# Fused layer norm, causal multi-head attention and fp8 dense branch as a hand-synchronised five-engine kernel with ring buffers and split-bf16 scores

A Trainium2 kernel in raw Bass, reviewed for correctness before it was run.

## The reference

~~~python
import numpy as np
import jax
import jax.numpy as jnp
def _softmax(x, axis=-1):
    return jax.nn.softmax(x, axis=axis)
def _gelu(x):
    return jax.nn.gelu(x, approximate=True)
def _silu(x):
    return jax.nn.silu(x)
def _sigmoid(x):
    return jax.nn.sigmoid(x)
def _layernorm(x, axis=-1, eps=1e-05):
    m = jnp.mean(x, axis=axis, keepdims=True)
    v = jnp.var(x, axis=axis, keepdims=True)
    return (x - m) / jnp.sqrt(v + eps)
def _scatter_add(tgt, idx, src, axis=0):
    return tgt.at[idx].add(src)
def _segment_sum(src, seg, n):
    return jax.ops.segment_sum(src, seg, n)
kernel_name = 'mk_prb_d1_jaxref_r8_747e66'
def setup_inputs(seed: int=0):
    np.random.seed(seed)
    _w = jnp.asarray
    def _L0_attn_setup():
        import jax, jax.numpy as jnp
        import numpy as np
        D_MODEL = 128
        NUM_HEADS = 16
        D_K = D_MODEL // NUM_HEADS
        BATCH, SEQ = (2, 256)
        key = jax.random.key(seed)
        k = jax.random.split(key, 5)
        std = np.sqrt(2.0 / (D_MODEL + D_MODEL)).astype(np.float32)
        return {'x': jax.random.normal(k[0], (BATCH, SEQ, D_MODEL), dtype=jnp.float32), 'WQ': jax.random.normal(k[1], (D_MODEL, D_MODEL), dtype=jnp.float32) * std, 'WK': jax.random.normal(k[2], (D_MODEL, D_MODEL), dtype=jnp.float32) * std, 'WV': jax.random.normal(k[3], (D_MODEL, D_MODEL), dtype=jnp.float32) * std, 'WO': jax.random.normal(k[4], (D_MODEL, D_MODEL), dtype=jnp.float32) * std}
    _L0_attn_in = _L0_attn_setup()
    def _L0_ffn_setup():
        import jax, jax.numpy as jnp
        import numpy as np
        FEATURES = 128
        D_IN = 128
        def fp8_gemm_optimized(x, input_scale, kernel, kernel_scale):
            s_in = input_scale[0]
            s_k = kernel_scale[0]
            x_q = (x.astype(jnp.float32) / s_in).astype(jnp.float8_e4m3fn)
            k_q = (kernel.astype(jnp.float32) / s_k).astype(jnp.float8_e4m3fn)
            y = jnp.dot(x_q.astype(jnp.float32), k_q.astype(jnp.float32), preferred_element_type=jnp.float32)
            return y * (s_in * s_k)
        key = jax.random.key(seed)
        kx, kk, kb = jax.random.split(key, 3)
        x = jax.random.normal(kx, (4, 1024, D_IN), dtype=jnp.float32)
        limit = np.sqrt(6.0 / (D_IN + FEATURES)).astype(np.float32)
        kernel = jax.random.uniform(kk, (D_IN, FEATURES), dtype=jnp.float32, minval=-limit, maxval=limit).astype(jnp.bfloat16)
        input_scale = jnp.ones((1,), dtype=jnp.float32)
        kernel_scale = jnp.ones((1,), dtype=jnp.float32)
        bias = jnp.zeros((FEATURES,), dtype=jnp.bfloat16)
        return {'x': x, 'kernel': kernel, 'input_scale': input_scale, 'kernel_scale': kernel_scale, 'bias': bias}
    _L0_ffn_in = _L0_ffn_setup()
    _d = {'L0_attn_x': _L0_attn_in['x'], 'L0_attn_WQ': _L0_attn_in['WQ'], 'L0_attn_WK': _L0_attn_in['WK'], 'L0_attn_WV': _L0_attn_in['WV'], 'L0_attn_WO': _L0_attn_in['WO'], 'L0_ffn_kernel': _L0_ffn_in['kernel'], 'L0_ffn_input_scale': _L0_ffn_in['input_scale'], 'L0_ffn_kernel_scale': _L0_ffn_in['kernel_scale'], 'L0_ffn_bias': _L0_ffn_in['bias']}
    _x0 = _d['L0_attn_x']
    _d['L0_attn_x'] = jax.random.normal(jax.random.fold_in(jax.random.key(seed), 1), (2, 1024, 128), dtype=_x0.dtype)
    del _x0
    return _d
def reference(L0_attn_x, L0_attn_WQ, L0_attn_WK, L0_attn_WV, L0_attn_WO, L0_ffn_kernel, L0_ffn_input_scale, L0_ffn_kernel_scale, L0_ffn_bias):
    def _L0_attn_ref(x, WQ, WK, WV, WO):
        import jax, jax.numpy as jnp
        import numpy as np
        D_MODEL = 128
        NUM_HEADS = 16
        D_K = D_MODEL // NUM_HEADS
        BATCH, SEQ = (2, 256)
        B, S, E = x.shape
        mask = jnp.where(jnp.triu(jnp.ones((S, S), dtype=bool), k=1), -jnp.inf, 0.0).astype(x.dtype)
        def heads(W):
            return (x @ W).reshape(B, S, NUM_HEADS, D_K).transpose(0, 2, 1, 3)
        Q, K, V = (heads(WQ), heads(WK), heads(WV))
        score = jnp.einsum('bhqd,bhkd->bhqk', Q, K) / jnp.sqrt(jnp.asarray(D_K, x.dtype))
        score = score + mask
        score = score - jnp.max(score, axis=-1, keepdims=True)
        score = jnp.exp(score)
        score = score / jnp.sum(score, axis=-1, keepdims=True)
        out = jnp.einsum('bhqk,bhkd->bhqd', score, V)
        out = out.transpose(0, 2, 1, 3).reshape(B, S, E)
        return out @ WO
    def _L0_ffn_ref(x, kernel, input_scale, kernel_scale, bias):
        import jax, jax.numpy as jnp
        import numpy as np
        FEATURES = 128
        D_IN = 128
        def fp8_gemm_optimized(x, input_scale, kernel, kernel_scale):
            s_in = input_scale[0]
            s_k = kernel_scale[0]
            x_q = (x.astype(jnp.float32) / s_in).astype(jnp.float8_e4m3fn)
            k_q = (kernel.astype(jnp.float32) / s_k).astype(jnp.float8_e4m3fn)
            y = jnp.dot(x_q.astype(jnp.float32), k_q.astype(jnp.float32), preferred_element_type=jnp.float32)
            return y * (s_in * s_k)
        dtype = jnp.bfloat16
        x = x.astype(dtype)
        orig_shape = x.shape
        x2 = x.reshape(-1, x.shape[-1])
        y = fp8_gemm_optimized(x2, input_scale, kernel, kernel_scale)
        y = y.astype(dtype) + bias
        return y.reshape(orig_shape[:-1] + (FEATURES,))
    x = L0_attn_x
    xn = _layernorm(x, axis=-1)
    x = x + _L0_attn_ref(xn, L0_attn_WQ, L0_attn_WK, L0_attn_WV, L0_attn_WO) + _L0_ffn_ref(xn, L0_ffn_kernel, L0_ffn_input_scale, L0_ffn_kernel_scale, L0_ffn_bias)
    return x
_drawn_inputs = setup_inputs
def setup_inputs(seed=0):
    import zlib
    import numpy as np
    out = dict(_drawn_inputs(seed))
    spreads = {'L0_ffn_bias': (0.0, 0.1)}
    factors = {}
    for name, (base, spread) in spreads.items():
        noise = np.random.default_rng([zlib.crc32(name.encode()), seed]).standard_normal(out[name].shape)
        drawn = base * np.exp(spread * noise) if base else spread * noise
        out[name] = jnp.asarray(drawn.astype(out[name].dtype))
    for name, factor in factors.items():
        out[name] = (out[name] * factor).astype(out[name].dtype)
    return out
~~~

## The kernel

A first version; none has passed the check yet.

The kernel computes x plus attention(LN(x)) plus an fp8-quantised dense branch, for two batches of 1024 tokens and 16 heads of width 8. Q and K are split into three bf16 parts, so that one 72-row bf16 matmul gives near-fp32 scores. A first pass finds row maxima through a three-bank PSUM ring, and the negated maxima enter the second pass as extra contraction rows. Groups of four heads run in a two-slot pipeline with explicit semaphores, while GpSimd quantises the dense branch and the results are projected and summed at the end.

~~~python
import concourse.bass as bass
from concourse import mybir
from contextlib import ExitStack
fp32 = mybir.dt.float32
bf16 = mybir.dt.bfloat16
fp8 = mybir.dt.float8e4
u32 = mybir.dt.uint32
ALU = mybir.AluOpType
ACT = mybir.ActivationFunctionType
AX = mybir.AxisListType
B, S, D = 2, 1024, 128
H = 16
DK = D // H
J = 4
GB = H // J
NG = B * GB
T = S // 128
C = 512
NC = S // C
TC = C // 128
NP = 3
SPLIT_ROWS = NP * NP * DK
PAD_ROWS = 96
MAX_ROWS = PAD_ROWS + NP
VW = 32
MASKED = -3.0e38
EPS = 1e-5
SCALE = float(DK) ** -0.5
BF16_ONES = 1.0019378662109375
FP8_TOP = 240.0
OVERFLOW = 7.3e35
P_RING = 6
S_RING = 2
A_RING = 3
def score_steps():
    steps = []
    for c in range(NC):
        first = TC * c
        for kb in range(first + 1):
            for pair in range(2):
                steps.append((c, [(C * n, 2 * pair + n, kb, 0, C, kb == first) for n in range(2)]))
        for pair in range(2):
            steps.append((c, [p for n in range(2) for p in (
                (C * n, 2 * pair + n, first + 1, 128, 384, True),
                (C * n + 384, 2 * pair + n, first + 3, 384, 128, True))]))
        steps.append((c, [(256 * j, j, first + 2, 256, 256, True) for j in range(J)]))
    return steps
def max_units():
    units = []
    for pair in (0, 2):
        for j in (pair, pair + 1):
            units.append((0, [(0, j, 3, 0, 4, True)], [(0, 1, 512, j, 3, None)]))
        for j in (pair, pair + 1):
            units.append((0, [(0, j, 2, 0, 3, True), (384, j, 0, 0, 1, True)],
                          [(0, 1, 384, j, 2, None), (384, 1, 128, j, 0, None)]))
        units.append((0, [(0, pair, 1, 0, 2, True), (256, pair + 1, 1, 0, 2, True)],
                      [(0, 2, 256, pair, 1, None)]))
    for pair in (0, 2):
        for j in (pair, pair + 1):
            for i in range(4, 8):
                units.append((1, [(0, j, i, 0, 4, False)], [(0, 1, 512, j, i, 0)]))
            units.append((1, [(0, j, 7, 4, 4, True)], [(0, 1, 512, j, 7, 1)]))
            units.append((1, [(0, j, 6, 4, 3, True), (384, j, 4, 4, 1, True)],
                          [(0, 1, 384, j, 6, 1), (384, 1, 128, j, 4, 1)]))
        units.append((1, [(0, pair, 5, 4, 2, True), (256, pair + 1, 5, 4, 2, True)],
                      [(0, 2, 256, pair, 5, 1)]))
    return units
STEPS = score_steps()
NSTEP = len(STEPS)
UNITS = max_units()
N0 = sum(c == 0 for c, _, _ in UNITS)
TURN = "turn"
RING = UNITS[:N0 + 4] + [(TURN, 0)] + [*UNITS[N0 + 4:], (TURN, 1)]
RING_ADD = -len(RING) % A_RING
NR = len(RING) + RING_ADD
Q0_FREE = sum(c == 0 for c, _ in STEPS)
K0_FREE = Q0_FREE + 2 * TC
VALUES = {}
_s = 0
while _s < NSTEP:
    _n = 1 if _s + 1 == NSTEP or STEPS[_s + 1][0] != STEPS[_s][0] else 2
    VALUES[_s + _n - 1 + 2] = list(range(_s, _s + _n))
    _s += _n
O0_DONE = Q0_FREE - 1 + 2
TURN1_PLACE = NSTEP - 1
FIRST_PLACE = 3
PLACES = {}
for _n in range(len(RING) - 1):
    PLACES.setdefault(FIRST_PLACE + _n * (TURN1_PLACE - FIRST_PLACE) // (len(RING) - 1), []).append(_n)
PLACES.setdefault(TURN1_PLACE, []).append(len(RING) - 1)
def attention_kernel(nc, x, wq, wk, wv, wo, wf, s_in, s_k, bias, out):
    ctx = ExitStack()
    with ctx:
        def sb(name, shape, dt):
            return ctx.enter_context(nc.sbuf_tensor(name, shape, dt))
        def sem(name):
            return ctx.enter_context(nc.semaphore(name))
        parts_dram = nc.dram_tensor("parts_dram", (2, NG, NP, 32, S), bf16, kind="Internal").ap()
        raw_dram = nc.dram_tensor("raw_dram", (NG, 128, S), fp32, kind="Internal").ap()
        xs = sb("xs", [128, B * T, D], fp32)
        xn = sb("xn", [128, B * T, D], fp32)
        stats = sb("stats", [128, B * T, 6], fp32)
        moments = sb("moments", [128, B * T, 2], fp32)
        std = sb("std", [128, B * T], fp32)
        rstd = sb("rstd", [128, B * T], fp32)
        eps = sb("eps", [128, 1], fp32)
        w_sb = sb("w_sb", [128, 4, D], fp32)
        w_qk = sb("w_qk", [128, 2, D], fp32)
        wf_sb = sb("wf_sb", [128, D], bf16)
        bias_sb = sb("bias_sb", [128, D], bf16)
        scales = sb("scales", [128, 2], fp32)
        inverse = sb("inverse", [128, 2], fp32)
        half_inverse = sb("half_inverse", [128, 2], fp32)
        scale_both = sb("scale_both", [128, 1], fp32)
        identf = sb("identf", [128, 128], fp32)
        identb = sb("identb", [128, 128], bf16)
        mask_qk = sb("mask_qk", [128, 128], bf16)
        mask_kq = sb("mask_kq", [128, 128], bf16)
        xnT = sb("xnT", [128, B * S], fp32)
        xnTb = sb("xnTb", [128, B * S], bf16)
        parts = sb("parts", [128, 2, NP, B * S], bf16)
        rest = sb("rest", [128, 2, C], fp32)
        qk1 = sb("qk1", [128, 2, S], fp32)
        v_all = sb("v_all", [128, NG, T, 32], fp32)
        xq = sb("xq", [128, B * S], bf16)
        kq = sb("kq", [128, D], bf16)
        f_a = sb("f_a", [128, C], fp32)
        f_b = sb("f_b", [128, C], fp32)
        f_c = sb("f_c", [128, C], fp32)
        f8_big = sb("f8_big", [128, C], fp8)
        f8_small = sb("f8_small", [128, C], fp8)
        qr = sb("qr", [128, 2, NC, J, C], bf16)
        kr = sb("kr", [128, 2, NC, J, C], bf16)
        vr = sb("vr", [128, 2, T, J, VW], fp32)
        probs = sb("probs", [128, P_RING, 2 * C], fp32)
        part_max = sb("part_max", [128, J * TC, 2], fp32)
        neg_max = sb("neg_max", [128, NC, J * TC], fp32)
        max_rest = sb("max_rest", [J * TC, 128], fp32)
        max_parts = sb("max_parts", [J * TC, NC, NP, 128], bf16)
        raw_sb = sb("raw_sb", [128, NC, C], fp32)
        att = sb("att", [128, NC * B, C], fp32)
        sums = sb("sums", [128, NC * B, C], fp32)
        y_sb = sb("y_sb", [128, 2, TC, D], bf16)
        ffn = sb("ffn", [128, B * T, D], bf16)
        y_out = sb("y_out", [128, NC * B, TC, D], fp32)
        ps = ctx.enter_context(nc.psum_tensor("ps", [128, 8, C], fp32))
        ps_scores = ps[:, 0:4, :].rearrange("p (s b) c -> p s (b c)", s=S_RING)
        ps_max = ps[:, 4:7, :]
        ps_out = ps[:, 7, :]
        x_loaded = [sem(f"x_loaded{b}") for b in range(B)]
        w_loaded = sem("w_loaded")
        f_loaded = sem("f_loaded")
        w_turned = sem("w_turned")
        consts_zero = sem("consts_zero")
        consts = sem("consts")
        rows_set = sem("rows_set")
        norm = sem("norm")
        std_ready = sem("std_ready")
        eps_set = sem("eps_set")
        xn_ready = sem("xn_ready")
        turned = sem("turned")
        xnT_ready = sem("xnT_ready")
        q_ready = sem("q_ready")
        k_ready = sem("k_ready")
        v_ready = sem("v_ready")
        hi_ready = sem("hi_ready")
        v_copied = sem("v_copied")
        qk1_ready = sem("qk1_ready")
        prep_chain = sem("prep_chain")
        parts_ready = sem("parts_ready")
        parts1_chain = sem("parts1_chain")
        g0_stored = [sem(f"g0_stored{c}") for c in range(NC)]
        stored = sem("stored")
        stored1 = sem("stored1")
        rows_loaded = [[sem(f"rows_loaded{s}{c}") for c in range(NC)] for s in range(2)]
        v_slot_ready = sem("v_slot_ready")
        scores_ready = sem("scores_ready")
        probs_ready = sem("probs_ready")
        probs_free = sem("probs_free")
        out_ready = sem("out_ready")
        out_free = sem("out_free")
        raw_stored = [sem(f"raw_stored{c}") for c in range(NC)]
        bank_ready = sem("bank_ready")
        bank_free = sem("bank_free")
        max_ready = sem("max_ready")
        max_chain = sem("max_chain")
        max_split = sem("max_split")
        max_rows = [sem(f"max_rows{c}") for c in range(NC)]
        quantised = sem("quantised")
        ffn_chain = sem("ffn_chain")
        ffn_ready = sem("ffn_ready")
        ffn_scaled = sem("ffn_scaled")
        ffn_done = sem("ffn_done")
        att_loaded = [sem(f"att_loaded{n}") for n in range(NC * B)]
        att_ready = sem("att_ready")
        fin_chain = sem("fin_chain")
        y_ready = sem("y_ready")
        y_used = sem("y_used")
        y_out_ready = sem("y_out_ready")
        out_stored = sem("out_stored")
        block = ctx.enter_context(nc.Block())
        x_tiles = x.rearrange("b (t p) d -> b p t d", p=128)
        out_tiles = out.rearrange("b (t p) d -> b p t d", p=128)
        NLOOP = (NG - 2) // 2
        @block.sync
        def _(sp):
            for b in range(B):
                sp.dma_start(xs[:, b * T:(b + 1) * T, :], x_tiles[b]).then_inc(x_loaded[b], 16)
                if b == 0:
                    for n, w in enumerate((wq, wk, wv)):
                        sp.dma_start(w_sb[:, n, :], w).then_inc(w_loaded, 16)
            def load_rows(G, s, c, what):
                if "q" in what:
                    for r in range(NP):
                        sp.dma_start(qr[24 * r:24 * r + 24, s, c, :, :],
                                     parts_dram[0, G].rearrange("p (d j) t -> (p d) j t", j=J)[:, :, c * C:(c + 1) * C]
                                     ).then_inc(rows_loaded[s][c], 16)
                if "k" in what:
                    for r in range(NP):
                        for p in range(NP):
                            o = 24 * r + DK * p
                            sp.dma_start(kr[o:o + DK, s, c, :, :],
                                         parts_dram[1, G, r].rearrange("(d j) t -> d j t", j=J)[:, :, c * C:(c + 1) * C]
                                         ).then_inc(rows_loaded[s][c], 16)
            for c in range(NC):
                sp.wait_ge(parts_ready, c + 1)
                for t in range(2):
                    sp.dma_start(parts_dram[t, 0, :, :, c * C:(c + 1) * C].rearrange("p r t -> r p t"),
                                 parts[0:32, t, :, c * C:(c + 1) * C]).then_inc(g0_stored[c], 16)
            for c in range(NC):
                sp.wait_ge(g0_stored[c], 32)
                if c == 0:
                    sp.wait_ge(rows_set, 2)
                load_rows(0, 0, c, "qk")
            sp.wait_ge(stored, 16 * 2 * NC * (GB - 1))
            for c in range(NC):
                load_rows(1, 1, c, "qk")
            def store_raw(G, c, done):
                sp.wait_ge(out_free, done + 1)
                sp.dma_start(raw_dram[G, :, c * C:(c + 1) * C], raw_sb[:, c, :]).then_inc(raw_stored[c], 16)
            def store_max_rows(G, s, c):
                sp.wait_ge(max_split, NC * G + c + 1)
                for p in range(NP):
                    sp.dma_start(qr[PAD_ROWS + p:PAD_ROWS + p + 1, s, c, :, :].rearrange("a j t -> a (j t)"),
                                 max_parts[:, c, p, :]).then_inc(max_rows[c], 16)
            def group(G, s, loads, maxima):
                if maxima:
                    pass
                if loads:
                    sp.wait_ge(scores_ready, NSTEP * G + Q0_FREE)
                    load_rows(G + 2, s, 0, "q")
                store_raw(G, 0, NC * G + 1)
                if maxima:
                    store_max_rows(G + 1, 1 - s, 0)
                if loads:
                    sp.wait_ge(scores_ready, NSTEP * G + K0_FREE)
                    load_rows(G + 2, s, 0, "k")
                    sp.wait_ge(scores_ready, NSTEP * (G + 1))
                    load_rows(G + 2, s, 1, "qk")
                if maxima:
                    store_max_rows(G + 1, 1 - s, 1)
            def group_end(G):
                store_raw(G, 1, NC * G + 2)
            for c in range(NC):
                store_max_rows(0, 0, c)
            sp.wait_ge(stored1, 16 * 2 * GB)
            with sp.Fori(0, NLOOP) as it:
                for s in range(2):
                    group(2 * it + s, s, True, True)
                    group_end(2 * it + s)
            group(NG - 2, 0, False, True)
            group_end(NG - 2)
            def load_att(b, c):
                src = raw_dram[b * GB:(b + 1) * GB, :, c * C:(c + 1) * C].rearrange("g (j r) t -> (g j) r t", j=J)
                n = b * NC + c
                sp.dma_start(att[:, n, :], src[:, 0:DK, :]).then_inc(att_loaded[n], 16)
                sp.dma_start(sums[:, n, :], src[:, DK:2 * DK, :]).then_inc(att_loaded[n], 16)
            for c in range(NC):
                sp.wait_ge(raw_stored[c], 16 * (GB + 1))
                load_att(0, c)
            group(NG - 1, 1, False, False)
            sp.wait_ge(raw_stored[0], 16 * (NG + 1))
            load_att(1, 0)
            def store_out(n):
                sp.wait_ge(y_out_ready, n + 1)
                b, c = divmod(n, NC)
                sp.dma_start(out_tiles[b, :, c * TC:(c + 1) * TC, :], y_out[:, n, :, :]).then_inc(out_stored, 16)
            store_out(0)
            store_out(1)
            group_end(NG - 1)
            sp.wait_ge(raw_stored[1], 16 * (NG + 1))
            load_att(1, 1)
            store_out(2)
            store_out(3)
            sp.wait_ge(out_stored, 16 * NC * B)
        @block.gpsimd
        def _(pool):
            pool.memset(identf[:], 0.0).then_inc(consts_zero, 1)
            pool.memset(identb[:], 0.0).then_inc(consts_zero, 1)
            pool.memset(mask_qk[:], 0.0).then_inc(consts_zero, 1)
            pool.memset(mask_kq[:], 0.0).then_inc(consts_zero, 1)
            pool.wait_ge(consts_zero, 4)
            for m in (identf, identb):
                pool.affine_select(out=m[:], in_=m[:], compare_op=ALU.not_equal, fill=1.0, base=0,
                                   pattern=[[-1, 128]], channel_multiplier=1).then_inc(consts, 1)
            pool.affine_select(out=mask_qk[:], in_=mask_qk[:], compare_op=ALU.is_ge, fill=MASKED, base=0,
                               pattern=[[-1, 128]], channel_multiplier=1).then_inc(consts, 1)
            pool.affine_select(out=mask_kq[:], in_=mask_kq[:], compare_op=ALU.is_ge, fill=MASKED, base=0,
                               pattern=[[1, 128]], channel_multiplier=-1).then_inc(consts, 1)
            pool.memset(qr[64:PAD_ROWS].rearrange("p s c j t -> p (s c j t)").bitcast(u32), 0).then_inc(rows_set, 1)
            pool.memset(vr[:], 1.0).then_inc(rows_set, 1)
            for n, w in enumerate((s_in, s_k)):
                pool.dma_start(scales[:, n:n + 1], w.rearrange("(a n) -> a n", a=1).broadcast_to([128, 1])).then_inc(f_loaded, 16)
            pool.dma_start(bias_sb[:], bias.rearrange("(a n) -> a n", a=1).broadcast_to([128, D])).then_inc(f_loaded, 16)
            pool.dma_start(wf_sb[:], wf).then_inc(f_loaded, 16)
            pool.dma_start(w_sb[:, 3, :], wo).then_inc(f_loaded, 16)
            for c in range(NC):
                pool.wait_ge(parts_ready, c + 1)
                for t in range(2):
                    for g in range(1, GB):
                        pool.dma_start(parts_dram[t, g, :, :, c * C:(c + 1) * C].rearrange("p r t -> r p t"),
                                       parts[32 * g:32 * g + 32, t, :, c * C:(c + 1) * C]).then_inc(stored, 16)
            def copy_v(G, s):
                pool.tensor_copy(vr[:, s, :, :, 0:DK],
                                 v_all[:, G, :, :].rearrange("p t (j d) -> p t j d", j=J)).then_inc(v_slot_ready, 1)
            pool.wait_ge(v_copied, 2)
            pool.wait_ge(rows_set, 3)
            copy_v(0, 0)
            copy_v(1, 1)
            done = 0
            for t in range(2):
                pool.wait_ge(qk1_ready, 2 * t + 2)
                src = qk1[:, t, :]
                to = [parts[:, t, p, S:2 * S] for p in range(NP)]
                for step in range(4):
                    if step == 0:
                        ins = pool.tensor_copy(to[0], src)
                    elif step == 1:
                        ins = pool.tensor_tensor(src, src, to[0], ALU.subtract)
                    elif step == 2:
                        ins = pool.tensor_copy(to[1], src)
                    else:
                        ins = pool.tensor_tensor(to[2], src, to[1], ALU.subtract)
                    done += 1
                    ins.then_inc(parts1_chain, 1)
                    pool.wait_ge(parts1_chain, done)
                for g in range(GB):
                    pool.dma_start(parts_dram[t, GB + g].rearrange("p r t -> r p t"),
                                   parts[32 * g:32 * g + 32, t, :, S:2 * S]).then_inc(stored1, 16)
            pool.wait_ge(f_loaded, 16 * 5)
            pool.wait_ge(norm, 3)
            pool.wait_ge(xnT_ready, B * NC)
            pool.tensor_copy(xnTb[:], xnT[:]).then_inc(ffn_chain, 1)
            pool.wait_ge(ffn_chain, 1)
            done = 1
            work = [(wf_sb[:, :], kq[:, :], 1)] + [
                (xnTb[:, n * C:(n + 1) * C], xq[:, n * C:(n + 1) * C], 0) for n in range(B * NC)]
            count = 0
            for src, dst, n in work:
                w = src.shape[1]
                a, bb, cc, big, small = f_a[:, 0:w], f_b[:, 0:w], f_c[:, 0:w], f8_big[:, 0:w], f8_small[:, 0:w]
                for ins in (
                    lambda: pool.tensor_scalar(a, src, half_inverse[:, n:n + 1], FP8_TOP, ALU.mult, ALU.min),
                    lambda: pool.tensor_scalar(a, a, -FP8_TOP, None, ALU.max),
                    lambda: pool.tensor_copy(big, a, saturate=False),
                    lambda: pool.tensor_copy(cc, big),
                    lambda: pool.tensor_scalar(bb, cc, -0.5, 0.5, ALU.max, ALU.min),
                    lambda: pool.tensor_tensor(cc, cc, bb, ALU.subtract),
                    lambda: pool.tensor_scalar(cc, cc, 2.0, None, ALU.mult),
                    lambda: pool.tensor_scalar(a, src, inverse[:, n:n + 1], 1.0, ALU.mult, ALU.min),
                    lambda: pool.tensor_scalar(a, a, -1.0, None, ALU.max),
                    lambda: pool.tensor_copy(small, a, saturate=False),
                    lambda: pool.tensor_tensor(cc, cc, small, ALU.add),
                    lambda: pool.tensor_scalar(a, cc, OVERFLOW, None, ALU.mult),
                    lambda: pool.tensor_tensor(bb, a, a, ALU.subtract),
                ):
                    ins().then_inc(ffn_chain, 1)
                    done += 1
                    pool.wait_ge(ffn_chain, done)
                pool.tensor_tensor(dst, cc, bb, ALU.add).then_inc(quantised, 1)
                count += 1
                pool.wait_ge(quantised, count)
            def next_v(G, s):
                pool.wait_ge(probs_free, NSTEP * (G + 1) + P_RING)
                copy_v(G + 2, s)
            with pool.Fori(0, NLOOP) as it:
                for s in range(2):
                    next_v(2 * it + s, s)
            for n in range(B * NC):
                pool.wait_ge(ffn_scaled, n + 1)
                pool.tensor_tensor(ffn[:, n * TC:(n + 1) * TC, :], y_sb[:, n % 2, :, :],
                                   bias_sb[:, :].unsqueeze(1).broadcast_to([128, TC, D]), ALU.add).then_inc(ffn_done, 1)
        @block.scalar
        def _(act):
            act.wait_ge(w_loaded, 48)
            for n in range(2):
                act.activation(w_qk[:, n, :].rearrange("p (g d j) -> p g d j", g=GB, j=J),
                               w_sb[:, n, :].rearrange("p (g j d) -> p g d j", g=GB, j=J), ACT.Copy).then_inc(w_turned, 1)
            for b in range(B):
                act.wait_ge(norm, b + 1)
                act.wait_ge(eps_set, 1)
                act.activation(std[:, b * T:(b + 1) * T], moments[:, b * T:(b + 1) * T, 1], ACT.Sqrt,
                               bias=eps[:, 0:1]).then_inc(std_ready, 1)
                for c in range(NC):
                    n = b * NC + c
                    act.wait_ge(turned, n + 1)
                    act.activation(xnT[:, n * C:(n + 1) * C], ps[:, n, :], ACT.Copy).then_inc(xnT_ready, 1)
                for c in range(NC):
                    n = b * NC + c
                    bq, bk, bv = PREP_BANKS[n]
                    if b == 0:
                        act.wait_ge(q_ready, n + 1)
                        act.activation(parts[:, 0, 0, n * C:(n + 1) * C], ps[:, bq, :], ACT.Copy).then_inc(hi_ready, 1)
                        act.wait_ge(k_ready, n + 1)
                        act.activation(parts[:, 1, 0, n * C:(n + 1) * C], ps[:, bk, :], ACT.Copy).then_inc(hi_ready, 1)
                    else:
                        act.wait_ge(q_ready, n + 1)
                        act.activation(qk1[:, 0, c * C:(c + 1) * C], ps[:, bq, :], ACT.Copy).then_inc(qk1_ready, 1)
                        act.wait_ge(k_ready, n + 1)
                        act.activation(qk1[:, 1, c * C:(c + 1) * C], ps[:, bk, :], ACT.Copy).then_inc(qk1_ready, 1)
                    act.wait_ge(v_ready, n + 1)
                    act.activation(
                        v_all[:, b * GB:(b + 1) * GB, c * TC:(c + 1) * TC, :],
                        ps[:, bv, :].rearrange("p (t g e) -> p g t e", t=TC, g=GB), ACT.Copy).then_inc(v_copied, 1)
            def exp_step(G, n, step):
                act.wait_ge(scores_ready, n + 1)
                act.wait_ge(probs_free, n + 1)
                act.activation(probs[:, step % P_RING, :], ps_scores[:, step % S_RING, :], ACT.Exp,
                               scale=SCALE).then_inc(probs_ready, 1)
            def copy_out(G, c):
                act.wait_ge(out_ready, NC * G + c + 1)
                act.wait_ge(raw_stored[c], 16 * (G + 1))
                act.activation(raw_sb[:, c, :], ps_out, ACT.Copy).then_inc(out_free, 1)
            def group(G, last=False):
                for step in range(2, NSTEP):
                    exp_step(G, NSTEP * G + step, step)
                    if step == O0_DONE:
                        copy_out(G, 0)
                if not last:
                    for step in range(2):
                        exp_step(G, NSTEP * (G + 1) + step, step)
                    copy_out(G, 1)
            act.sem_inc(probs_free, P_RING)
            act.sem_inc(out_free, 1)
            act.sem_inc(raw_stored[0], 16)
            act.sem_inc(raw_stored[1], 16)
            for step in range(2):
                exp_step(0, step, step)
            with act.Fori(0, NLOOP) as it:
                for s in range(2):
                    group(2 * it + s)
            group(NG - 2)
            for step in range(2, 7):
                exp_step(NG - 1, NSTEP * (NG - 1) + step, step)
            copy_out(NG - 1, 0)
            for step in range(7, NSTEP):
                exp_step(NG - 1, NSTEP * (NG - 1) + step, step)
                n = step - 7
                if n < B * NC:
                    act.wait_ge(ffn_ready, n + 1)
                    if n >= 2:
                        act.wait_ge(ffn_done, n - 1)
                    act.activation(y_sb[:, n % 2, :, :], ps_max[:, 0, :].rearrange("p (t d) -> p t d", d=D),
                                   ACT.Copy, scale=scale_both[:, 0:1]).then_inc(ffn_scaled, 1)
            copy_out(NG - 1, 1)
        @block.vector
        def _(dve):
            dve.memset(eps[:], EPS).then_inc(eps_set, 1)
            dve.memset(kr[64:128].rearrange("p s c j t -> p (s c j t)").bitcast(fp32), BF16_ONES).then_inc(rows_set, 1)
            chain = 0
            def link(ins):
                nonlocal chain
                chain += 1
                ins.then_inc(prep_chain, 1)
                dve.wait_ge(prep_chain, chain)
            def layer_norm(b):
                dve.wait_ge(x_loaded[b], 16)
                tiles = range(b * T, (b + 1) * T)
                for n in tiles:
                    last = dve.bn_stats(stats[:, n, :], xs[:, n, :])
                link(last)
                for n in tiles:
                    last = dve.bn_aggr(moments[:, n, :], stats[:, n, :])
                last.then_inc(norm, 1)
                dve.wait_ge(std_ready, b + 1)
                link(dve.reciprocal(rstd[:, b * T:(b + 1) * T], std[:, b * T:(b + 1) * T]))
                for n in tiles:
                    dve.tensor_scalar(xn[:, n, :], xs[:, n, :], moments[:, n, 0:1], rstd[:, n:n + 1],
                                      ALU.subtract, ALU.mult).then_inc(xn_ready, 1)
            def split(c):
                for t in range(2):
                    bank = PREP_BANKS[c][t]
                    cols = slice(c * C, (c + 1) * C)
                    dve.wait_ge(hi_ready, 2 * c + t + 1)
                    link(dve.tensor_tensor(rest[:, t, :], ps[:, bank, :], parts[:, t, 0, cols], ALU.subtract))
                    link(dve.tensor_copy(parts[:, t, 1, cols], rest[:, t, :]))
                    last = dve.tensor_tensor(parts[:, t, 2, cols], rest[:, t, :], parts[:, t, 1, cols], ALU.subtract)
                    if t == 0:
                        link(last)
                    else:
                        last.then_inc(parts_ready, 1)
            layer_norm(0)
            for c in range(NC):
                split(c)
            layer_norm(1)
            dve.wait_ge(f_loaded, 16 * 5)
            link(dve.reciprocal(inverse[:], scales[:]))
            link(dve.tensor_scalar(half_inverse[:], inverse[:], 0.5, None, ALU.mult))
            dve.tensor_tensor(scale_both[:], scales[:, 0:1], scales[:, 1:2], ALU.mult).then_inc(norm, 1)
            CHAIN = 2 * 4 + 1
            def maxima(G):
                links = 0
                def linked(ins):
                    nonlocal links
                    links += 1
                    ins.then_inc(max_chain, 1)
                    dve.wait_ge(max_chain, CHAIN * G + links)
                for n, unit in enumerate(RING):
                    dve.wait_ge(bank_ready, NR * G + n + 1)
                    bank = ps_max[:, n % A_RING, :]
                    if unit[0] == TURN:
                        c = unit[1]
                        rows = bank[0:J * TC, 0:128]
                        if not (isinstance(G, int) and G == 0):
                            dve.wait_ge(max_rows[c], 16 * NP * G)
                        to = [max_parts[:, c, p, :] for p in range(NP)]
                        linked(dve.tensor_copy(to[0], rows))
                        ins = dve.tensor_tensor(max_rest[:], rows, to[0], ALU.subtract)
                        linked(ins)
                        dve.sem_inc(bank_free, 1 + (RING_ADD if n == len(RING) - 1 else 0))
                        linked(dve.tensor_copy(to[1], max_rest[:]))
                        linked(dve.tensor_tensor(to[2], max_rest[:], to[1], ALU.subtract))
                        dve.sem_inc(max_split, 1)
                        continue
                    c, _, reductions = unit
                    for col, segs, length, j, i, part in reductions:
                        src = bank[:, col:col + segs * length].rearrange("p (a b) -> p a b", a=segs)
                        at = J * 0 + j * TC + i % TC
                        end = at + TC * (segs - 1) + 1
                        if part is None:
                            last = dve.tensor_reduce(neg_max[:, 0, at:end:TC], src, AX.X, ALU.max, negate=True)
                        else:
                            last = dve.tensor_reduce(part_max[:, at:end:TC, part], src, AX.X, ALU.max)
                    last.then_inc(bank_free, 1)
                    if n == N0 - 1:
                        dve.wait_ge(bank_free, NR * G + n + 1 + A_RING)
                        dve.sem_inc(max_ready, 1)
                    if n == len(RING) - 2:
                        dve.wait_ge(bank_free, NR * G + n + 1 + A_RING)
                        linked(dve.tensor_reduce(neg_max[:, 1, :], part_max[:], AX.X, ALU.max, negate=True))
                        dve.sem_inc(max_ready, 1)
            dve.sem_inc(bank_free, A_RING)
            maxima(0)
            with dve.Fori(0, NLOOP) as it:
                for s in range(2):
                    maxima(2 * it + s + 1)
            maxima(NG - 1)
            fin = 0
            def fin_link(ins):
                nonlocal fin
                fin += 1
                ins.then_inc(fin_chain, 1)
                dve.wait_ge(fin_chain, fin)
            def finish_att(n):
                dve.wait_ge(att_loaded[n], 32)
                fin_link(dve.reciprocal(sums[:, n, :], sums[:, n, :]))
                dve.tensor_tensor(att[:, n, :], att[:, n, :], sums[:, n, :], ALU.mult).then_inc(att_ready, 1)
            def finish_out(n):
                dve.wait_ge(y_ready, n + 1)
                tiles = slice(n * TC, (n + 1) * TC)
                ins = dve.tensor_tensor(y_out[:, n, :, :], ps_max[:, 1 + n % 2, :].rearrange("p (t d) -> p t d", d=D),
                                        xs[:, tiles, :], ALU.add)
                ins.then_inc(y_used, 1)
                dve.wait_ge(y_used, n + 1)
                dve.wait_ge(ffn_done, n + 1)
                dve.tensor_tensor(y_out[:, n, :, :], y_out[:, n, :, :], ffn[:, tiles, :], ALU.add).then_inc(y_out_ready, 1)
            finish_att(0)
            finish_att(1)
            finish_out(0)
            finish_out(1)
            finish_att(2)
            finish_out(2)
            finish_att(3)
            finish_out(3)
        @block.tensor
        def _(pe):
            pe.wait_ge(consts, 4)
            pe.wait_ge(w_loaded, 48)
            pe.wait_ge(w_turned, 2)
            for b in range(B):
                for c in range(NC):
                    n = b * NC + c
                    for i in range(TC):
                        pe.wait_ge(xn_ready, n * TC + i + 1)
                        last = pe.transpose(ps[:, n, i * 128:(i + 1) * 128], xn[:, n * TC + i, :], identf[:])
                    last.then_inc(turned, 1)
                for c in range(NC):
                    n = b * NC + c
                    bq, bk, bv = PREP_BANKS[n]
                    pe.wait_ge(xnT_ready, n + 1)
                    if n >= 2:
                        if n == 2:
                            pe.wait_ge(parts_ready, 1)
                            pe.wait_ge(v_copied, 1)
                        if n == 3:
                            pe.wait_ge(parts_ready, 2)
                            pe.wait_ge(v_copied, 2)
                    moving = xnT[:, n * C:(n + 1) * C]
                    pe.matmul(ps[:, bq, :], w_qk[:, 0, :], moving, start=True, stop=True).then_inc(q_ready, 1)
                    pe.matmul(ps[:, bk, :], w_qk[:, 1, :], moving, start=True, stop=True).then_inc(k_ready, 1)
                    for i in range(TC):
                        last = pe.matmul(ps[:, bv, i * 128:(i + 1) * 128], xnT[:, (n * TC + i) * 128:(n * TC + i + 1) * 128],
                                         w_sb[:, 2, :], start=True, stop=True)
                    last.then_inc(v_ready, 1)
            def ring_unit(G, s, n):
                unit = RING[n]
                bank = ps_max[:, n % A_RING, :]
                if unit[0] == TURN:
                    c = unit[1]
                    pe.wait_ge(max_ready, NC * G + c + 1)
                    pe.wait_ge(bank_free, NR * G + n + 1)
                    pe.transpose(bank[0:J * TC, 0:128], neg_max[:, c, :], identf[:]).then_inc(
                        bank_ready, 1 + (RING_ADD if n == len(RING) - 1 else 0))
                    return
                c, pieces, _ = unit
                if n == 0 or n == N0:
                    half = G // 2 if isinstance(G, int) else None
                pe.wait_ge(bank_free, NR * G + n + 1)
                for col, j, i, k0, nk, diag in pieces:
                    width = nk * 128
                    q0 = (i % TC) * 128
                    last = pe.matmul(bank[:, col:col + width], qr[0:PAD_ROWS, s, i // TC, j, q0:q0 + 128],
                                     kr[0:PAD_ROWS, s, k0 // TC, j, (k0 % TC) * 128:(k0 % TC) * 128 + width],
                                     start=True, stop=not diag)
                    if diag:
                        last = pe.matmul(bank[:, col + width - 128:col + width], identb[:], mask_qk[:],
                                         start=False, stop=True)
                last.then_inc(bank_ready, 1)
            def pass_a(G, s, turn, ns):
                for n in ns:
                    if n == 0:
                        pe.wait_ge(rows_loaded[s][0], 16 * 12 * (turn + 1))
                    if n == N0:
                        pe.wait_ge(rows_loaded[s][1], 16 * 12 * (turn + 1))
                    ring_unit(G, s, n)
            def scores(G, s, n, step):
                c, pieces = STEPS[step]
                if step == 0 or step == Q0_FREE:
                    pe.wait_ge(max_rows[c], 16 * NP * (G + 1))
                if not (isinstance(n, int) and n < S_RING):
                    pe.wait_ge(probs_ready, n + 1 - S_RING)
                for col, j, kb, q0, width, diag in pieces:
                    to = ps_scores[:, step % S_RING, :]
                    last = pe.matmul(to[:, col:col + width],
                                     kr[0:MAX_ROWS, s, kb // TC, j, (kb % TC) * 128:(kb % TC) * 128 + 128],
                                     qr[0:MAX_ROWS, s, c, j, q0:q0 + width], start=True, stop=not diag)
                    if diag:
                        last = pe.matmul(to[:, col:col + 128], identb[:], mask_kq[:], start=False, stop=True)
                last.then_inc(scores_ready, 1)
            def values(G, s, place):
                steps = VALUES.get(place)
                if steps is None:
                    return
                c = STEPS[steps[0]][0]
                first, final = steps[0] in (0, Q0_FREE), steps[-1] in (Q0_FREE - 1, NSTEP - 1)
                if steps[0] == 0:
                    pe.wait_ge(v_slot_ready, G + 1)
                if first:
                    pe.wait_ge(out_free, NC * G + c + 1)
                pe.wait_ge(probs_ready, NSTEP * G + steps[-1] + 1)
                todo = sorted(((k, step, p) for step in steps for k, p in enumerate(
                    sorted(STEPS[step][1], key=lambda p: (p[2], p[1])))), key=lambda e: (e[2][2], e[2][1]))
                for m, (_, step, (col, j, kb, q0, width, _)) in enumerate(todo):
                    ins = pe.matmul(ps_out[32 * j:32 * j + 32, q0:q0 + width], vr[:, s, kb, j, :],
                                    probs[:, step % P_RING, col:col + width], start=(kb == 0), stop=(kb == TC * c + 2),
                                    skip_group_check=True)
                if final:
                    ins.then_inc(out_ready, 1)
                    pe.wait_ge(out_ready, NC * G + c + 1)
                    pe.sem_inc(probs_free, len(steps))
                else:
                    ins.then_inc(probs_free, len(steps))
            def group(G, s, turn, following=True, extra=None):
                for place in range(2, NSTEP + 2):
                    if place < NSTEP:
                        scores(G, s, NSTEP * G + place, place)
                    elif following:
                        scores(G + 1, 1 - s, NSTEP * (G + 1) + place - NSTEP, place - NSTEP)
                    if following:
                        pass_a(G + 1, 1 - s, turn, PLACES.get(place, []))
                    values(G, s, place)
                    if extra:
                        extra(place)
            pass_a(0, 0, 0, range(len(RING)))
            for step in range(2):
                scores(0, 0, step, step)
            with pe.Fori(0, NLOOP) as it:
                for s in range(2):
                    group(2 * it + s, s, it + s)
            group(NG - 2, 0, NG // 2 - 1)
            def dense(n):
                if n == 0:
                    pe.wait_ge(bank_free, NR * NG + A_RING)
                    pe.wait_ge(quantised, 1 + B * NC)
                else:
                    pe.wait_ge(ffn_scaled, n)
                for i in range(TC):
                    t = n * TC + i
                    last = pe.matmul(ps_max[:, 0, i * 128:(i + 1) * 128], xq[:, t * 128:(t + 1) * 128], kq[:],
                                     start=True, stop=True)
                last.then_inc(ffn_ready, 1)
            def project(n):
                pe.wait_ge(att_ready, n + 1)
                if n >= 2:
                    pe.wait_ge(y_used, n - 1)
                if n == 0:
                    pe.wait_ge(f_loaded, 16 * 5)
                for i in range(TC):
                    last = pe.matmul(ps_max[:, 1 + n % 2, i * 128:(i + 1) * 128], att[:, n, i * 128:(i + 1) * 128],
                                     w_sb[:, 3, :], start=True, stop=True)
                last.then_inc(y_ready, 1)
            def last_group_extra(place):
                if 7 <= place < 7 + B * NC:
                    dense(place - 7)
                if place == 11:
                    project(0)
                if place == 13:
                    project(1)
            group(NG - 1, 1, 0, following=False, extra=last_group_extra)
            project(2)
            project(3)
PREP_BANKS = [(4, 5, 6), (7, 0, 1), (4, 5, 6), (7, 0, 1)]
_INS = ['L0_attn_x', 'L0_attn_WQ', 'L0_attn_WK', 'L0_attn_WV', 'L0_attn_WO', 'L0_ffn_kernel',
        'L0_ffn_input_scale', 'L0_ffn_kernel_scale', 'L0_ffn_bias']
def kernel(**inputs):
    import numpy as _np
    import concourse.bacc as _bacc
    from concourse import mybir as _mybir
    from concourse.bass_utils import run_bass_kernel_spmd as _run
    nc = _bacc.Bacc("TRN2", target_bir_lowering=False, num_devices=1)
    arrays, args = {}, []
    for name in _INS:
        a = _np.ascontiguousarray(inputs[name])
        arrays[f"in_{name}"] = a
        args.append(nc.dram_tensor(f"in_{name}", a.shape, _mybir.dt.from_np(a.dtype), kind="ExternalInput").ap())
    out = nc.dram_tensor("out", (B, S, D), fp32, kind="ExternalOutput").ap()
    attention_kernel(nc, *args, out)
    r = _run(nc, [arrays], core_ids=[0])
    return r.results[0]["out"]
~~~

## The check

The check is the build for the chip, then a run in the instruction-level simulator with its race detector on. The run must end, and the outputs must be finite and agree with the reference within bounds. The ways it can end:

A. it passes
B. a data race: two accesses to the same memory (SBUF, PSUM or DRAM) that nothing orders, a PSUM bank conflict among them
C. a semaphore race: a wait that different increments can meet, or an increment or clear that is not ordered with a wait and can change what the wait sees
D. deadlock or hang: instructions wait on each other for ever, whether the build finds the cycle, the simulator stops, or the run times out
E. NaN or inf turns up in an output or on the way
F. wrong values: finite, but they differ from the reference by more than the check allows
G. a read of memory that was never written or still holds another tile's data, or an access out of bounds
H. the build refuses the kernel: no space, an operand or instruction that the hardware rules do not allow, or a check of the builder such as low-precision accumulation
I. the chip stops the program with an error

## The review, before the run

**Batch-1 split on GpSimd (least trusted).** ScalarE fills `qk1` inside `for c in range(NC)`, Q before K. The increments of `qk1_ready` are therefore: 1 = Q chunk 0, 2 = K chunk 0, 3 = Q chunk 1, 4 = K chunk 1.

GpSimd runs `pool.wait_ge(qk1_ready, 2 * t + 2)` and then reads `src = qk1[:, t, :]`, all 1024 columns. For t=0 the wait is 2, which covers only Q chunk 0 and K chunk 0. Columns 512..1023 of Q belong to increment 3. The earlier GpSimd waits (`v_copied` 2, `rows_set` 3, `parts_ready` 2) all concern batch 0, so nothing orders this read after ScalarE's write. The in-place `tensor_tensor(src, src, to[0], ...)` races with that write too. If GpSimd arrives early, it reads NaN fill. The wait for t=1 is 4 and is correct.

**PSUM handover from preparation to the rings.** `PREP_BANKS[2]` is (4, 5, 6), read by ScalarE into `qk1` and `v_all`. `pass_a(0, ...)` then writes banks 4..6 through `ps_max`. PE's gates are `rows_loaded[0][0]`, which descends from batch-0 parts, and `bank_free`. The latter starts with `dve.sem_inc(bank_free, A_RING)`, after DVE has waited on `std_ready` and `f_loaded`, but on nothing that follows ScalarE's chunk-2 copies.

PE's last waits on ScalarE are `xnT_ready` 4 and `v_copied` 2. Both precede the chunk-2 copies in ScalarE's program. Nothing orders those reads against the new matmuls.

Banks 0 and 1 have the same gap: chunk-3 K and V reads against `scores(0, 0, 0, 0)`, which skips the `probs_ready` wait for n<2. Timing probably separates them, but no semaphore does. The Trainium skill's page "PSUM — Partial Sum Buffer" requires guarding per bank and quadrant. Bank 7 is safe, because `values` waits on `probs_ready` before its matmuls, and the `ACT.Exp` activations that raise it follow all ScalarE preparation.

**`rows_set`.** There are three increments: qr and vr on GpSimd, kr on DVE. SP waits for 2. Counts alone allow {qr, vr} without kr. However, SP has already waited on `g0_stored[0]`, which follows `parts_ready` and so the earlier DVE memset of kr; qr precedes vr. The data is ordered, but a strict semaphore check could object.

**Steady-state counts.**
- NSTEP=18, divisible by P_RING=6 and S_RING=2. `Q0_FREE`=5 and `K0_FREE`=13 match the last readers of qr and kr chunk 0.
- RING has 38 entries and RING_ADD=1, so NR=39 is divisible by 3. `bank_ready` and `bank_free` both advance 39 per group.
- CHAIN=9 equals 4+4 split links plus one reduction.
- `rows_loaded` gets 12 DMAs per turn, matching `16 * 12 * (turn + 1)`.
- `max_parts` reuse is held by `max_rows[c] >= 48*G`. This also keeps DMAs of different groups from mixing in one count.
- `probs_free` starts at 6, and each `values` call returns its step count. `out_free` and `raw_stored` credits balance.
- Trips: DVE 1+6+1, PE 6+2, SP 6+2, all eight groups. No wait cycle found; the tail through `dense`, `project` and `store_out` also progresses.

**Layout and initialisation.** Pass A contracts 96 rows, with qr rows 72..95 zero and kr ones. Pass B contracts 99, with maxima against ones. Value matmuls open with kb=0 over the full 512 columns, so later partial accumulation finds its bits set. The masks and the (head, block, query) order of the maxima agree. SBUF totals about 193 KB per partition and fits.

**Numerics.** Nine part products keep near-fp32 scores. The mask value is finite in bf16. The half-scale fp8 path covers ±448 and uses the full-scale path below 1.

**Build risks.** Two DMAs have equal element counts but different shapes: [1, 2048] against [16, 128], and [128, 512] against [16, 8, 512].

The missing Q-chunk-1 edge and the missing bank edges are unordered accesses, which the race detector should report. Early NaN and the `rows_set` count are the main alternatives.

A 3%, B 63%, C 14%, D 3%, E 6%, F 2%, G 4%, H 4%, I 1%

Forecast: B

## The result

The version failed with a data race.

~~~text
RaceCondition: Serialization hazard (Pool instruction with Q7 core 4 writing SBUF partitions 64-79 then Pool instruction with Q7 core 0 writing SBUF partitions 64-79): the earlier instruction is Pool instruction #13 and engine Pool is only synchronized with Pool instructions through #8 when the current instruction issues; two Q7 cores both reading, or both writing, the same 16 SBUF partitions at the same time can corrupt data and hang the Pool engine (seen on trn2 hardware). Make the Pool engine wait for the earlier instruction's completion before it issues the current one.
Earlier instruction:
I-384 :  PL TensorScalarAffineSelect out=[dt.bfloat16@mask_kq_set:[[128, 128], [1, 128]]] in=[R[Pool_val_-10374682_385], dt.bfloat16@mask_kq_set:[[128, 128], [1, 128]]] base=0 pattern=[[1, 128]] channel_multiplier=-1 compare_op=AluOpType.is_ge fill_value=nan  update:S[consts]++1
Current instruction:
I-387 :  PL Memset out=[dt.uint32@qr_set+262144:[[4096, 32], [1, 4096]]] mode=Const constant=0  update:S[rows_set]++1
~~~

## The repair

A later version passed the same check. Against the failing version:

~~~diff
--- before.py
+++ after.py
@@ -307,7 +307,9 @@
                                pattern=[[-1, 128]], channel_multiplier=1).then_inc(consts, 1)
             pool.affine_select(out=mask_kq[:], in_=mask_kq[:], compare_op=ALU.is_ge, fill=MASKED, base=0,
                                pattern=[[1, 128]], channel_multiplier=-1).then_inc(consts, 1)
+            pool.wait_ge(consts, 4)
             pool.memset(qr[64:PAD_ROWS].rearrange("p s c j t -> p (s c j t)").bitcast(u32), 0).then_inc(rows_set, 1)
+            pool.wait_ge(rows_set, 2)
             pool.memset(vr[:], 1.0).then_inc(rows_set, 1)
             for n, w in enumerate((s_in, s_k)):
                 pool.dma_start(scales[:, n:n + 1], w.rearrange("(a n) -> a n", a=1).broadcast_to([128, 1])).then_inc(f_loaded, 16)
@@ -329,7 +331,7 @@
             copy_v(1, 1)
             done = 0
             for t in range(2):
-                pool.wait_ge(qk1_ready, 2 * t + 2)
+                pool.wait_ge(qk1_ready, 2 * (NC - 1) + t + 1)
                 src = qk1[:, t, :]
                 to = [parts[:, t, p, S:2 * S] for p in range(NP)]
                 for step in range(4):
@@ -691,6 +693,7 @@
                     values(G, s, place)
                     if extra:
                         extra(place)
+            pe.wait_ge(v_copied, B * NC)
             pass_a(0, 0, 0, range(len(RING)))
             for step in range(2):
                 scores(0, 0, step, step)
~~~

## Which parts matter

Each of these was run through the same check:

- only the part of the repair at lines 310 to 311 (from `pool.memset(qr[64:PAD_ROWS].rearrange("p s c j t -> p (s c j t)").bitc`) of the failing version: read memory that it had not written, or went out of bounds ("RuntimeError: Attempt to read data for sbuf tensor qk1 (id: 29) accessed memory that's partially uninitialized")
- only the part of the repair at lines 332 to 332 (from `pool.wait_ge(qk1_ready, 2 * t + 2)`) of the failing version: failed with a data race, as before
- only the part of the repair at lines 694 to 694 (from `pass_a(0, 0, 0, range(len(RING)))`) of the failing version: failed with a data race, as before
- the repair without its part at lines 310 to 311 (from `pool.memset(qr[64:PAD_ROWS].rearrange("p s c j t -> p (s c j t)").bitc`) of the failing version: failed with a data race, as before
- the repair without its part at lines 332 to 332 (from `pool.wait_ge(qk1_ready, 2 * t + 2)`) of the failing version: read memory that it had not written, or went out of bounds ("RuntimeError: Attempt to read data for sbuf tensor qk1 (id: 29) accessed memory that's partially uninitialized")
- the repair without its part at lines 694 to 694 (from `pass_a(0, 0, 0, range(len(RING)))`) of the failing version: failed with a data race ("PsumBankConflict: PSUM bank conflict (core 0): PE WRITE(ps) and the earlier Activation READ(ps) both use PSUM bank 4, partitions 0-31, and nothing orders them: the earlier instruction is Activation instruction #15 and engine PE is only synchronized with Activation instructions through #14. Two engines may not access one 2048-byte PSUM bank within the same 32-partition quadrant at the same time, reads included and whether or not their bytes overlap (here partitions 0-127 on Activation and 0-127 on PE): the bank is one single-ported RAM per partition and t")

## Why

The version lacked orderings in three independent places. The one that stopped the run is in GpSimd's opening lines.

**The reported fault.** The last mask select, over all 128 partitions, is followed at once by
`pool.memset(qr[64:PAD_ROWS].rearrange("p s c j t -> p (s c j t)").bitcast(u32), 0)`.
The message's offset confirms the start: 262144 / 4096 = row 64, with 32 partitions. The select writes partitions 64-79 with Q7 core 4. The memset writes the same partitions with Q7 core 0, so a Pool instruction's first core evidently serves its start partition (inferred from the message).

The buffers are different, `mask_kq` and `qr`. The hazard concerns two cores writing one 16-partition block at the same time. GpSimd's only earlier wait is `pool.wait_ge(consts_zero, 4)`, which covers the first memsets but not the selects. Hence the select is instruction #13, while Pool is synchronised only through #8. The four selects among themselves all start at partition 0, so each core keeps its own partitions.

**Two faults behind it.**
- `pool.wait_ge(qk1_ready, 2 * t + 2)` gives 2 for t=0. ScalarE increments in the order Q chunk 0, K chunk 0, Q chunk 1, K chunk 1. The copy of all 1024 Q columns can therefore start before columns 512..1023 exist. The runs show this as a read of partially uninitialised `qk1`.
- `pass_a(0, 0, 0, ...)` writes banks 4 to 6 with no wait on ScalarE's chunk-2 reads. Counting ScalarE's activations from one gives 2 weight copies, then 1 + 2 + 6 for batch 0, then 1 + 2 for batch 1, which makes 14. Number 15 is the Q copy out of bank 4, since `PREP_BANKS[2]` starts with 4. The message names #15, bank 4, with PE synchronised through #14, which is `xnT_ready` 4.

**The repair.**
- `pool.wait_ge(consts, 4)` waits for all four selects before the `qr` memset. `pool.wait_ge(rows_set, 2)` waits for the `qr` memset before `vr` is filled over 128 partitions, where core 4 would meet core 0 again. Before `vr` is issued only the `kr` and `qr` memsets can have counted, so 2 means exactly those. It thereby also makes SP's wait for 2 unambiguous by its count alone.
- `2 * (NC - 1) + t + 1` gives 3 and 4, which are the increments of the second chunk of Q and of K.
- `pe.wait_ge(v_copied, B * NC)` waits for 4. ScalarE copies Q and K before V in each chunk, so this covers every preparation read by ScalarE, banks 0 and 1 included. It cannot block for ever, because PE has already issued all the preparation matmuls.

All of these wait for the real completion, so they cure the faults and do not merely quiet the check.

**What the runs decide.** Either other part alone still gives the first race. The GpSimd part alone moves the failure to `qk1`. The repair without the `qk1` part fails on `qk1`, and without the PE part it fails on bank 4. All three parts are needed, but only the first removes the printed message.

**Not settled.** The two waits of the GpSimd part were not separated, so the need for `pool.wait_ge(rows_set, 2)` is argued by analysis (not run). Whether the old `rows_set` counts would have been refused on their own was also not run. Nothing shows whether `scores` would have been reported on banks 0 and 1.

## On a chip

It may fail there too, though no run on a chip was made: the tool message says that two Q7 cores writing the same 16 partitions at the same time can corrupt data and hang the Pool engine, and that this was seen on trn2 hardware; the Trainium skill's "GPSIMD Engine Reference" supports the premise that consecutive Pool instructions are no barrier between cores. The PSUM overlap behind it would raise an error and spoil data according to the skill's "PSUM — Partial Sum Buffer", if the two accesses coincide; a matmul that overwrote the bank before ScalarE's read would spoil the copy as well. No run on a chip shows either.

## The review in hindsight

The letter was right, but the fault that stopped the run is not in the review. In the `rows_set` paragraph it wrote "qr precedes vr" and "The data is ordered". That argument is about what SP finds after its wait, and no run contradicts it; it did not ask whether two Q7 cores could write the same partitions at the same time. It never examined how the `qr` memset follows the mask selects.

The code gave the cue. `pool.wait_ge(consts_zero, 4)` guards the selects, yet nothing guards the next instruction, which starts at partition 64 after a run of instructions starting at 0. The GPSIMD skill page says that consecutive Pool instructions do not hold the cores together. It describes stale reads and gives core k its own 16 partitions, so core 0 writing partitions 64-79 is shown only by the message.

The review's two named causes were both real, and the repair fixes both. The step through the four `qk1_ready` increments was exact. That fault surfaced as an uninitialised read, which the review mentioned ("it reads NaN fill") while forecasting that the race detector would report it. The PSUM step, "PE's last waits on ScalarE are `xnT_ready` 4 and `v_copied` 2", matches the later message to the instruction. The remark that the `rows_set` counts alone allow {qr, vr} without kr was also sound, and the repair happens to close that.

## What to carry to other kernels

On GpSimd, check every instruction that starts at a partition other than that of any earlier instruction not yet waited for: without a completion wait, different Q7 cores can both read, or both write, the same 16 partitions at the same time even when the buffers are disjoint. When one semaphore counts several interleaved writes of one engine, list the increments in program order and find which number completes the whole region that the reader takes. When a pipeline reuses PSUM banks after a preparation phase, name the wait that covers the last reader of each bank on every engine that reads it. A first error can hide others, so correct every missing edge and not only the one reported.
